# A change to a kernel

A Trainium2 kernel in raw Bass. Each change is traced through the code before it is run; then its result is given, and at the end why.

## The inputs

From the reference program:

~~~python
kernel_name = 'mk_decoder_postln_d1_seqx_r8_44c269'
~~~

The reference program's inputs, by name, type and shape:

~~~text
x: float32 [32, 64, 256]
ctx_512: float32 [32, 64, 64]
L0_attn_Wq: float32 [192, 256]
L0_attn_Wk: float32 [192, 256]
L0_attn_Wv: float32 [384, 256]
L0_attn_Wa: float32 [6, 256]
L0_attn_Wb: float32 [6, 256]
L0_attn_A_log: float32 [6]
L0_attn_dt_bias: float32 [6]
L0_attn_conv_q_w: float32 [192, 1, 4]
L0_attn_conv_k_w: float32 [192, 1, 4]
L0_attn_conv_v_w: float32 [384, 1, 4]
L0_attn_Wg: float32 [384, 256]
L0_attn_norm_w: float32 [64]
L0_attn_Wo: float32 [256, 384]
L0_xattn_q_norm_w: float32 [256]
L0_xattn_k_norm_w: float32 [64]
L0_xattn_w_out: float32 [256, 256]
L0_ffn_wa: float32 [256, 16]
L0_ffn_rg: float32 [16, 256, 128]
L0_ffn_rgb: float32 [16, 128]
L0_ffn_rw1: float32 [16, 256, 128]
L0_ffn_rb1: float32 [16, 128]
L0_ffn_rw2: float32 [16, 128, 256]
L0_ffn_rb2: float32 [16, 256]
L0_ffn_sg: float32 [2, 256, 128]
L0_ffn_sgb: float32 [2, 128]
L0_ffn_sw1: float32 [2, 256, 128]
L0_ffn_sb1: float32 [2, 128]
L0_ffn_sw2: float32 [2, 128, 256]
L0_ffn_sb2: float32 [2, 256]
~~~

## The kernel

This version passes the check below. Parts that the changes do not touch are left out, as marked.

~~~python
from contextlib import ExitStack
import numpy as np
import concourse.bass as bass
from concourse import mybir
F32 = mybir.dt.float32
BF16 = mybir.dt.bfloat16
U32 = mybir.dt.uint32
ALU = mybir.AluOpType
ACT = mybir.ActivationFunctionType
AXX = mybir.AxisListType.X
B, T, D = 32, 64, 256
NTOK = B * T
P = 128
NT = NTOK // P
KD = D // P
H, DK, DV = 6, 32, 64
HH = H // 2
KR = HH * DK
# ... lines 19 to 24 left out
NCH = 7
# ... lines 26 to 35 left out
BL = 32
# ... lines 37 to 45 left out
C_KM = C_HM + HH
# ... lines 47 to 55 left out
def constants():
# ... lines 57 to 66 left out
    c[:, C_HSEL:C_HSEL + 32] = (p // DK == a) & (a < HH) & (p < KR)
    c[:, C_HM:C_HM + HH] = p // DK == np.arange(HH)[None, :]
# ... lines 69 to 88 left out
W_NORM = W_TAP + NCH * KSZ
# ... lines 90 to 101 left out
def build(nc, xt_d, x_d, ctx_d, consts_d, row_d, col_d, wc_d, wg_d, wo_d, wout_d, wa_d, wexp_d, bias_d, out_d):
    with ExitStack() as ctx:
# ... lines 104 to 115 left out
        scores_dr = nc.dram_tensor("scores_dr", [NT, P, H * T], F32, kind="Internal").ap()
# ... lines 117 to 120 left out
        inverse_dr = nc.dram_tensor("inverse_dr", [B, 2, BL, 2, HH * BL], F32, kind="Internal").ap()
# ... lines 122 to 128 left out
        xT = sb("xT", KD * NTOK)
        xn = sb("xn", NT * D)
        arena = sb("arena", 4 * NTOK)
# ... lines 132 to 153 left out
        xT3 = xT[:].rearrange("p (k n) -> p k n", k=KD)
# ... lines 155 to 162 left out
        T_G, T_C, T_NK, T_RQ, T_A, T_B = range(6)
        stats = small[:, 6 * NT * H:7 * NT * H]
        rq_tab = small[:, 7 * NT * H:7 * NT * H + NT]
        s_cst = dma_sem("weights_and_constants_in")
        s_wg = dma_sem("gate_weights_in")
        s_wo = dma_sem("out_weights_in")
        s_xt = [dma_sem(f"xt_in{g}") for g in range(NG)]
        s_xn = dma_sem("x_and_context_in")
        s_sc_out = [dma_sem(f"scores_out{u}") for u in range(2)]
        s_blk_in = dma_sem("blocks_in")
        s_inv_out = dma_sem("inverse_out")
        s_out = [dma_sem(f"out_done{u}") for u in range(2)]
        s_pair_in = [dma_sem(f"pair_in{b}") for b in range(2)]
        s_idb = counted("dve", "bf16_masks_ready")
        s_xs = counted("pool", "group_staged")
        s_gmm = counted("pe", "gate_projected")
        s_gev = counted("act", "gate_evacuated")
        s_proj = counted("pe", "channels_projected")
        s_tap0 = counted("act", "first_tap_done")
        s_tap = counted("dve", "taps_summed")
        s_conv = counted("dve", "convolved")
        s_silu = counted("act", "channels_activated")
        s_sq = counted("pool", "squares_ready")
        s_ss = counted("pe", "square_sums_ready")
        s_ssev = counted("act", "square_sums_evacuated")
        s_sst = counted("pe", "square_sums_turned")
        s_n2 = counted("dve", "square_sums_by_token")
        s_vtr = counted("pe", "values_turned")
        s_vev = counted("act", "values_by_token")
        s_gk = counted("act", "gating_act_step")
        s_gd = counted("dve", "gating_dve_step")
        s_pw = counted("pool", "pool_weight_step")
        xs = work[:, 0:KD * GT].rearrange("p (k n) -> p k n", k=KD)
        ybuf = work[:, 1024:1024 + 4 * GT].rearrange("p (j n) -> p j n", j=4)
        vs = work[:, 3072:3072 + 3 * GT].rearrange("p (j n) -> p j n", j=3)
        sqs = work[:, 4608:4608 + 4 * GT].rearrange("p (j n) -> p j n", j=4)
        ssb = work[:, 6656:6656 + GT]
        BANK = [0, 1, 2, 3, 0, 1, 2]
        taps = colp[:, W_TAP:W_TAP + NCH * KSZ].rearrange("p (j k) -> p j k", k=KSZ)
        def bank_free(j, g):
            return NCH * g + (j - 4 if j >= 4 else min(j + 4, 6 if j < 3 else 3) - NCH if j < 3 else 3 - NCH) + 1
        kst = work[:, 0:2 * 2 * P].rearrange("p (u f n) -> p u f n", u=2, f=2)
        blk = work[:, 512:512 + 2 * 2 * 2 * HH * P].rearrange("p (u f q h n) -> p u f q h n", u=2, f=2, q=2, h=HH)
        gst = work[:, 3584:3584 + 2 * H * T].rearrange("p (u h t) -> p u h t", u=2, h=H)
        est = work[:, 4352:4352 + 2 * H * T].rearrange("p (u h t) -> p u h t", u=2, h=H)
        rst = work[:, 5120:5120 + 2 * H * T].rearrange("p (u h t) -> p u h t", u=2, h=H)
        ast = work[:, 5888:5888 + 2 * H * T].rearrange("p (u h t) -> p u h t", u=2, h=H)
        s_kst = counted("act", "keys_staged")
        s_kblk = counted("pool", "key_blocks_ready")
        s_qblk = counted("dve", "query_blocks_ready")
        s_gst = counted("pool", "decays_spread")
        s_dmm = counted("pe", "decay_sums_ready")
        s_kmm = counted("pe", "products_ready")
        s_e = counted("act", "decay_factors_ready")
# ... lines 217 to 223 stand in the diff
        tmp_p = work[:, 7512:7512 + 256].rearrange("p (h n) -> p h n", h=1)
        s_invd = counted("dve", "inversion_dve_step")
        s_invp = counted("pool", "inversion_pool_step")
        def invert(eng, sem, h0, nh, tmp):
            eng.memset(nb[:, h0:h0 + nh], 0.0).then_inc(sem, 1)
            eng.wait_ge(sem, at(1))
            for h in range(h0, h0 + nh):
                ins = eng.memset(nb_flat[:, h * BL:h * BL + (HH * BL + 1) * (BL - 1) + 1:HH * BL + 1], 1.0)
            ins.then_inc(sem, 1)
            for k, t in enumerate(range(BL - 1, 0, -1)):
                w = BL - t
                prod = tmp[:, 0:nh, 0:t * w].rearrange("p h (i c) -> p h i c", i=t)
                eng.wait_ge(sem, at(2 + 2 * k))
                eng.tensor_tensor(prod, over(rb[:, h0:h0 + nh, 0:t, t], 3, w), over(nb[:, h0:h0 + nh, t, t:BL], 2, t),
                                  ALU.mult).then_inc(sem, 1)
                eng.wait_ge(sem, at(3 + 2 * k))
                eng.tensor_tensor(nb[:, h0:h0 + nh, 0:t, t:BL], nb[:, h0:h0 + nh, 0:t, t:BL], prod,
                                  ALU.subtract).then_inc(sem, 1)
        at_s = xT[:, 0:1536].rearrange("p (b u h t) -> p b u h t", b=2, u=2, h=H)
        roff = xT[:, 1536:2304].rearrange("p (b u h t) -> p b u h t", b=2, u=2, h=H)
        n32 = xT[:, 2304:3072].rearrange("p (b u h t) -> p b u h t", b=2, u=2, h=H)
        vp = xT[:, 3072:3840].rearrange("p (u h t) -> p u h t", u=2, h=H)
        wsol = arena[:, 6144:6912].rearrange("p (u c) -> p u c", u=2)
        ysb = arena[:, 6912:7680].rearrange("p (u c) -> p u c", u=2)
        og = work[:, 7768:8536].rearrange("p (u c) -> p u c", u=2)
        osq = work[:, 8536:9304].rearrange("p (u c) -> p u c", u=2)
        ogT = work[:, 9304:10072].rearrange("p (u k n) -> p u k n", u=2, k=3)
        xr = work[:, 10072:10584].rearrange("p (u c) -> p u c", u=2)
        sgr = work[:, 10584:11352].rearrange("p (u c) -> p u c", u=2)
        ms = work[:, 11352:11364].rearrange("p (u c) -> p u c", u=2)
        rs = work[:, 11364:11376].rearrange("p (u c) -> p u c", u=2)
        bn = work[:, 11376:11388].rearrange("p (u c) -> p u c", u=2)
        mv = work[:, 11388:11392].rearrange("p (u c) -> p u c", u=2)
        sd = work[:, 11392:11394].rearrange("p (u c) -> p u c", u=2)
        rsd = work[:, 11394:11396].rearrange("p (u c) -> p u c", u=2)
        eps = work[:, 11396:11397]
        s_zero = counted("dve", "correction_banks_cleared")
        s_vp = counted("pool", "scaled_values_ready")
        s_sgr = counted("pool", "scaled_gate_ready")
        s_w0 = counted("pe", "block_solves_ready")
        s_w = counted("act", "block_solves_in_sbuf")
        s_y0 = counted("pe", "coupling_ready")
        s_y = counted("act", "coupling_in_sbuf")
        s_z = counted("pe", "correction_ready")
        s_w2 = counted("dve", "solution_ready")
        s_o = counted("pe", "attended_ready")
        s_og = counted("dve", "gated_ready")
        s_osq = counted("pool", "gated_squares_ready")
        s_ms = counted("dve", "gated_square_sums_ready")
        s_rms = counted("act", "gated_rms_ready")
        s_rr = counted("dve", "gated_scale_ready")
        s_og2 = counted("pool", "normed_ready")
        s_ot = counted("pe", "normed_turned")
# ... lines 277 to 284 left out
        kblk = arena[:, 0:4096].rearrange("p (u f h n) -> p u f h n", u=2, f=2, h=8)
        prob = arena[:, 4096:6144].rearrange("p (u f h k) -> p u f h k", u=2, f=2, h=8)
        probT = arena[:, 6144:8192].rearrange("p (u f c) -> p u f c", u=2, f=2)
# ... lines 288 to 344 left out
        hbuf = arena[:, 0:2 * GT].rearrange("p (u c) -> p u c", u=2)
        ybf = arena[:, 1024:1024 + 2 * GT].rearrange("p (u c) -> p u c", u=2)
        logitT = arena[0:E, 0:NTOK]
        wab = sb("wab", KD * E)
        brow2 = work[:, 4608:4608 + NE * D // 2].bitcast(BF16)
        def route(k):
            return arena[:, 3072 + k * NT * E:3072 + (k + 1) * NT * E].rearrange("p (n e) -> p n e", e=E)
        elog, aff, lower, pick, pick2, spare, chosen, cum, cum2, slot = (route(k) for k in range(10))
        elog_flat = arena[:, 3072:3072 + NT * E]
        best = arena[:, 5632:5632 + 8 * NT].rearrange("p (k n) -> p k n", k=8)
        w_flat = arena[:, 5632 + 5 * NT:5632 + 7 * NT]
        byexp = arena[:, 5760:5760 + 8 * E].rearrange("p (k e) -> p k e", k=8)
        by_tile = arena[:, 6468:6468 + NSLOT * E].rearrange("p (j e) -> p j e", e=E)
        expert_f = arena[:, 7236:7236 + NSLOT]
        bn3 = arena[:, 7284:7332].rearrange("p (b t c) -> p b t c", b=2, t=4)
        mv3 = arena[:, 7332:7348].rearrange("p (b t c) -> p b t c", b=2, t=4)
        sd3 = arena[:, 7348:7356].rearrange("p (b t) -> p b t", b=2)
        ri3 = arena[:, 7356:7364].rearrange("p (b t) -> p b t", b=2)
        ob = arena[:, 0:2 * 4 * D].rearrange("p (b c) -> p b c", b=2)
# ... lines 364 to 392 left out
        s_yh = counted("dve", "slot_product_ready")
        s_yt = counted("pe", "slot_product_turned")
        s_yte = counted("dve", "slot_product_turned_in_sbuf")
        s_yo = counted("pe", "slot_output_ready")
        s_yoe = counted("act", "slot_output_in_sbuf")
        s_f1 = counted("dve", "expert_rows_added")
        s_rw = dma_sem("router_weights_in")
        s_x2 = counted("dve", "second_layernorm_done")
        s_x2t = counted("pe", "tokens_turned")
        s_x2e = counted("act", "tokens_turned_in_sbuf")
        s_lg = counted("pe", "router_logits_by_expert_ready")
        s_lt = counted("act", "router_logits_by_expert_in_sbuf")
        s_lgt = counted("pe", "router_logits_turned")
        s_el = counted("act", "router_exponentials_ready")
        s_rt = counted("dve", "routing_step")
        s_h = counted("pe", "hidden_ready")
        s_ge = counted("act", "gate_branch_ready")
        s_yy = counted("dve", "hidden_product_ready")
        s_eot = counted("pe", "expert_output_tile_ready")
        s_ac = counted("dve", "expert_output_added")
        s_bn3 = counted("dve", "last_layernorm_stats_step")
        s_sd3 = counted("act", "last_layernorm_deviation_ready")
        s_ri3 = counted("dve", "last_layernorm_scale_ready")
        s_ob = counted("dve", "output_rows_ready")
        PIN = 4
        block = ctx.enter_context(nc.Block())
        @block.sync
        def _(sp):
            for v in range(W4):
                sp.sem_inc(s_yout[v], 16)
            for u in range(2):
                sp.sem_inc(s_out[u], 16)
                sp.sem_inc(s_sc_out[u], 16)
            sp.dma_start(xT3[:, :, 0:GT], xt_d.rearrange("(k p) n -> p k n", k=KD)[:, :, 0:GT]).then_inc(s_xt[0], 16)
            sp.dma_start(wg3, wg_d.rearrange("(k p) c -> p k c", k=KD)).then_inc(s_wg, 16)
            sp.dma_start(wc3, wc_d.rearrange("(k p) c -> p k c", k=KD)).then_inc(s_cst, 16)
            sp.dma_start(colp[:], col_d).then_inc(s_cst, 16)
            sp.dma_start(consts[:], consts_d).then_inc(s_cst, 16)
            sp.dma_start(rowp[:], row_d.partition_broadcast(P)).then_inc(s_cst, 16)
            for g in range(1, NG):
                sp.dma_start(xT3[:, :, g * GT:(g + 1) * GT],
                             xt_d.rearrange("(k p) n -> p k n", k=KD)[:, :, g * GT:(g + 1) * GT]).then_inc(s_xt[g], 16)
            sp.dma_start(wo3, wo_d.rearrange("(k p) c -> p k c", k=3)).then_inc(s_wo, 16)
            sp.dma_start(wout3, wout_d.rearrange("(k p) c -> p k c", k=KD)).then_inc(s_wo, 16)
            sp.dma_start(x3, x_d.rearrange("(n p) d -> p n d", p=P)).then_inc(s_xn, 16)
            sp.dma_start(ctxn[:].rearrange("p (n c) -> p n c", c=CKV),
                         ctx_d.rearrange("(n p) c -> p n c", p=P)).then_inc(s_xn, 16)
            sp.dma_start(bsp[:, 0:BPC], bias_d).then_inc(s_brow, 16)
            sp.wait_ge(s_bs, at(1))
            sp.wait_ge(s_xn, 32)
            for j in range(0, NSLOT + 2, 2):
                sp.dma_start(slots_dr[j * P:(j + 2) * P].rearrange("(t p) d -> p t d", p=P), over(zero[:], 1, 2)
                             ).then_inc(s_zero_in, 16)
            sp.wait_ge(s_bs, at(6))
# ... lines 447 to 453 stand in the diff
                    sp.dma_start(scores_dr[bass.ds(n, 1)].rearrange("n p c -> p (n c)"),
                                 rst[:, u].rearrange("p h t -> p (h t)")).then_inc(s_sc_out[u], 16)
# ... lines 456 to 469 stand in the diff
                for f in range(2):
                    p0 = 64 * r + 32 * f
                    sp.dma_start(inverse_dr[:, r, :, f, :], nb_flat[p0:p0 + 32].rearrange("p (i c) -> p i c", i=BL)
                                 ).then_inc(s_inv_out, 16)
            sp.wait_ge(s_inv_out, 16 * 4)
            with sp.Fori(0, NT // 4) as k:
                for b in range(2):
                    i = 2 * k + b
                    sp.wait_ge(s_o, at(2 * (i - 1)))
                    sp.dma_start(at_s[:, b].rearrange("p u h t -> p u (h t)"),
                                 attend_dr[bass.ds(2 * i, 2)].rearrange("n p c -> p n c")).then_inc(s_pair_in[b], 16)
                    for u in range(2):
                        sp.dma_start(roff[:, b, u], scores_dr[bass.ds(2 * i + u, 1)].rearrange(
                            "n p (h q t) -> (n p) h q t", h=H, q=2)[:, :, 1]).then_inc(s_pair_in[b], 16)
                    sp.dma_start(n32[:, b].rearrange("p u h t -> p u (h t)"),
                                 inverse_dr[bass.ds(4 * i, 4)].rearrange("(n s) r i f c -> (s r i) n (f c)", s=2)
                                 ).then_inc(s_pair_in[b], 16)
            with sp.Fori(0, NT // 2) as i:
                for u in range(2):
                    n = 2 * i + u
                    sp.wait_ge(s_vb, at(n - 1))
                    sp.wait_ge(s_invp, at(64))
                    for z in range(2):
                        sp.dma_start(vdup[64 * z:64 * z + 64, u],
                                     ctx_d.rearrange("(n s k) c -> n k s c", s=2, k=T)[bass.ds(n, 1)]
                                     .rearrange("n k s c -> (n k) s c")).then_inc(s_vin[u], 16)
            sp.wait_ge(s_og, at(NT))
            sp.wait_ge(s_rsd, at(NT))
            for e in range(0, E, 4):
                sp.dma_start(wres[:, e * EW:(e + 4) * EW].rearrange("p (e c) -> p e c", e=4),
                             wexp_d[e:e + 4].rearrange("e p c -> p e c")).then_inc(s_wr, 16)
            sp.dma_start(wsh, wexp_d[E:NE].rearrange("e p c -> p e c")).then_inc(s_rw, 16)
            sp.dma_start(wab[:].rearrange("p (k e) -> p k e", k=KD),
                         wa_d.rearrange("(k p) e -> p k e", k=KD)).then_inc(s_rw, 16)
            sp.dma_start(brow2[0:3, :], bias_dr[:, E * 2 * F:]).then_inc(s_rw, 16)
            for b in range(2):
                sp.wait_ge(s_scat[b], 16 + 16 * NT)
            def load_rows(i):
                for v in range(W4):
                    sp.wait_ge(s_xgt, at(W4 * (i - 1) + v + 1))
                    sp.dma_start(xg[:, v, :], slots_dr[bass.ds((W4 * i + v) * P, P)]).then_inc(s_xg[v], 16)
            def store_rows(i):
                for v in range(W4):
                    j = W4 * i + v
                    sp.wait_ge(s_yoe, at(j + 1))
                    sp.dma_start(expert_dr[bass.ds(j * P, P)], yob[:, v, :]).then_inc(s_yout[v], 16)
            load_rows(0)
            load_rows(1)
            with sp.Fori(0, NSLOT // W4 - 2) as i:
                load_rows(i + 2)
                store_rows(i)
            store_rows(NSLOT // W4 - 2)
            store_rows(NSLOT // W4 - 1)
            with sp.Fori(0, NT // 8) as i:
# ... lines 524 to 533 left out
        def _(pe):
# ... lines 535 to 553 left out
            def sum_and_turn(g):
# ... lines 555 to 562 left out
                for j in range(3):
                    pe.wait_ge(s_silu, at(NCH * g + 5 + j))
# ... lines 565 to 584 left out
            project_channels(0, range(NCH))
# ... lines 586 to 588 left out
            with pe.Fori(0, NG - 2) as i:
                project_channels(i + 1, range(4))
                sum_and_turn(i)
                project_channels(i + 1, range(4, NCH))
# ... lines 593 to 595 left out
            project_channels(NG - 1, range(4, NCH))
# ... lines 597 to 599 left out
            pe.wait_ge(s_conv, at(NCH * NG))
            pe.wait_ge(s_idb, at(3))
            alone(pe)
            with pe.Fori(0, NT // 2) as i:
                for u in range(2):
# ... lines 605 to 617 left out
                    for f in range(2):
                        for s in range(2):
                            mm = pe.matmul(ps[64 * s:64 * s + 64, 2 + 2 * u + f, 0:2 * HH * T],
# ... lines 621 to 708 left out
            with pe.Fori(0, NT // 4 - 1) as k:
# ... lines 710 to 783 left out
            with pe.Fori(0, NT // 2 - 2) as i:
# ... lines 785 to 889 left out
                    alone(pe)
                    pe.transpose(ps[:, 2 * v + 1, 0:P], yhb[:, v, :], ident).then_inc(s_yt, 1)
            def outputs(i, which, last=False):
                for v in range(W4):
                    j = W4 * i + v
                    e = which[v]
                    pe.wait_ge(s_yte, at(j + 1))
                    if not last:
                        pe.wait_ge(s_xge, at(j + W4 + 1))
                    alone(pe)
                    o = ps[:, 2 * v, 0:D]
                    pe.matmul(o, onesb[0:3, :], brow2[0:3, bass.ds(e * D, D)], start=True, stop=False)
                    pe.matmul(o, yTb[:, v, :], wres[:, bass.ds(e * EW + 2 * KD * F, D)],
                              start=False, stop=True).then_inc(s_yo, 1)
            turn_rows(0)
            with pe.Fori(0, NSLOT // W4 - 1) as i:
                which = hidden(i)
                turn_rows(i + 1)
                turn_products(i)
                outputs(i, which)
            which = hidden(NSLOT // W4 - 1)
            turn_products(NSLOT // W4 - 1)
            outputs(NSLOT // W4 - 1, which, last=True)
        @block.scalar
        def _(act):
            start_counts(act, "act")
            act.wait_ge(s_cst, 64)
            def keep_gates(g):
                for m in range(SPG):
                    n = SPG * g + m
                    act.wait_ge(s_gmm, at(n + 1))
                    act.activation(sg[:, bass.ds(n * HV, HV)], ps[:, 4 + m % 2, 0:HV], ACT.Silu)
                    act.activation(ab[:, bass.ds(n * 2 * H, 2 * H)], ps[:, 4 + m % 2, HV:NGATE],
                                   ACT.Copy).then_inc(s_gev, 1)
            def first_tap(g, j):
                act.wait_ge(s_proj, at(NCH * g + j + 1))
                act.wait_ge(s_silu, at(bank_free(j, g)))
                act.activation(ybuf[0:ROWS[j], BANK[j], :], ps[0:ROWS[j], BANK[j], :], ACT.Copy,
                               scale=taps[0:ROWS[j], j, KSZ - 1:KSZ]).then_inc(s_tap0, 1)
            def silu(g, j):
                act.wait_ge(s_conv, at(NCH * g + j + 1))
                if j < 4:
                    dst = arena[0:KR, bass.ds(g * GT + j * NTOK, GT)]
                else:
                    dst = vs[:, j - 4, :]
                    act.wait_ge(s_vtr, at(3 * (g - 1) + j - 3))
                act.activation(dst, ybuf[0:ROWS[j], BANK[j], :], ACT.Silu).then_inc(s_silu, 1)
            def keep_sums_values(g):
                act.wait_ge(s_ss, at(g + 1))
                act.wait_ge(s_sst, at(g))
                act.activation(ssb, ps[:, 7, :], ACT.Copy).then_inc(s_ssev, 1)
                for j in range(3):
                    act.wait_ge(s_vtr, at(3 * g + j + 1))
                    act.activation(
# ... lines 944 to 958 stand in the diff
            keep_gates(1)
            with act.Fori(0, NG - 2) as i:
                first_channels(i + 1)
                keep_sums_values(i)
                last_channels(i + 1)
                keep_gates(i + 2)
            first_channels(NG - 1)
            keep_sums_values(NG - 2)
            last_channels(NG - 1)
            keep_sums_values(NG - 1)
            a_t, b_t = tab(T_A), tab(T_B)
            act.wait_ge(s_gd, at(2))
            act.activation(a_t, a_t, ACT.Exp, scale=-1.0).then_inc(s_gk, 1)
            act.activation(b_t, ab3[:, :, H:2 * H], ACT.Exp, scale=-1.0).then_inc(s_gk, 1)
            act.activation(rowp[:, R_ALOG:R_ALOG + H], rowp[:, R_ALOG:R_ALOG + H], ACT.Exp).then_inc(s_gk, 1)
            act.wait_ge(s_gk, at(1))
            act.activation(a_t, a_t, ACT.Ln, bias=1.0).then_inc(s_gk, 1)
            act.wait_ge(s_gd, at(5))
            act.activation(tab(T_NK).rearrange("p (n h) -> p n h", h=H), n23[:, :, H:2 * H],
                           ACT.Sqrt).then_inc(s_gk, 1)
            act.activation(tab(T_RQ).rearrange("p (n h) -> p n h", h=H), n23[:, :, 0:H],
                           ACT.Sqrt, scale=float(DK)).then_inc(s_gk, 1)
            with act.Fori(0, NT // 2) as i:
                for u in range(2):
                    n = 2 * i + u
                    act.wait_ge(s_kmm, at(n - 1))
                    for f in range(2):
                        ins = act.activation(kst[0:KR, u, f, :], arena[0:KR, bass.ds(n * P + (2 + f) * NTOK, P)], ACT.Copy)
                    ins.then_inc(s_kst, 1)
                    act.wait_ge(s_dmm, at(n + 1))
                    act.wait_ge(s_as, at(n - 1))
                    act.activation(est[:, u].rearrange("p h t -> p (h t)"), ps[:, u, 0:H * T], ACT.Exp).then_inc(s_e, 1)
            act.wait_ge(s_zero, at(2))
            act.wait_ge(s_kd, at(2))
            act.activation(rk, rk, ACT.Sqrt, bias=eps, scale=1.0 / CKV).then_inc(s_ka, 1)
            act.wait_ge(s_zero, at(3))
            def keep_solves(i):
                for u in range(2):
                    n = 2 * i + u
                    act.wait_ge(s_w0, at(n + 1))
                    act.wait_ge(s_o, at(n - 1))
                    act.activation(wsol[:, u, :], ps[:, u, 0:HV], ACT.Copy).then_inc(s_w, 1)
            def keep_coupling(i):
                for u in range(2):
                    n = 2 * i + u
                    act.wait_ge(s_y0, at(n + 1))
                    act.wait_ge(s_z, at(n - 1))
                    act.activation(ysb[:, u, :], ps[:, 2 + u, 0:HV], ACT.Copy).then_inc(s_y, 1)
            def head_roots(i):
                for u in range(2):
                    n = 2 * i + u
                    act.wait_ge(s_ms, at(n + 1))
                    act.activation(ms[:, u, :], ms[:, u, :], ACT.Sqrt, bias=eps, scale=1.0 / DV).then_inc(s_rms, 1)
            def keep_heads(i):
# ... lines 1013 to 1025 left out
            with act.Fori(0, NT // 2 - 1) as i:
# ... lines 1027 to 1078 left out
            with act.Fori(0, NT // 2 - 2) as i:
# ... lines 1080 to 1139 left out
            with act.Fori(0, NSLOT // W4 - 1) as i:
# ... lines 1141 to 1145 left out
            with act.Fori(0, NT // 8) as i:
# ... lines 1147 to 1152 left out
        def _(dve):
# ... lines 1154 to 1167 left out
            def convolve(g, tiles):
                for j in tiles:
                    m = NCH * g + j
# ... lines 1171 to 1180 left out
            def keep_sums(g):
                dve.wait_ge(s_sst, at(g + 1))
                for f in range(2):
                    ins = dve.tensor_copy(
                        n2[:, bass.ds(SPG * 2 * H * g, SPG * 2 * H)].rearrange(
                            "p (m q f h) -> p m q f h", m=SPG, q=2, f=2)[:, :, :, f, :],
                        ps[:, 6, :].rearrange("p (m q f c) -> p m q f c", m=SPG, q=2, f=2)[:, :, :, f, 0:HH])
                ins.then_inc(s_n2, 1)
            convolve(0, range(NCH))
            with dve.Fori(0, NG - 1) as i:
                convolve(i + 1, range(4))
                keep_sums(i)
                convolve(i + 1, range(4, NCH))
# ... lines 1194 to 1200 left out
            dve.scalar_tensor_tensor(a_t, g_t, -1.0, g_t, ALU.mult, ALU.max).then_inc(s_gd, 1)
            dve.wait_ge(s_gd, at(2))
            dve.tensor_scalar(g_t, g_t, 0.0, None, ALU.max).then_inc(s_gd, 1)
            dve.wait_ge(s_n2, at(NG))
            dve.tensor_scalar(n2[:], n2[:], 1e-6, None, ALU.add).then_inc(s_gd, 1)
            dve.wait_ge(s_gd, at(4))
            dve.tensor_copy(c_t.rearrange("p (n h) -> p n h", h=H), n23[:, :, H:2 * H]).then_inc(s_gd, 1)
            dve.wait_ge(s_gk, at(4))
            dve.tensor_tensor(g_t, g_t, a_t, ALU.add).then_inc(s_gd, 1)
            dve.wait_ge(s_gd, at(6))
            dve.scalar_tensor_tensor(g_t, g_t, -1.0, over(rowp[:, R_ALOG:R_ALOG + H], 1, NT),
                                     ALU.mult, ALU.mult).then_inc(s_gd, 1)
            dve.scalar_tensor_tensor(c_t, b_t, 1.0, c_t, ALU.add, ALU.mult).then_inc(s_gd, 1)
            dve.wait_ge(s_gd, at(8))
            dve.reciprocal(c_t, c_t).then_inc(s_gd, 1)
            dve.wait_ge(s_gk, at(6))
            dve.reciprocal(tab(T_RQ), tab(T_RQ)).then_inc(s_gd, 1)
            dve.wait_ge(s_gd, at(9))
            def query_blocks(n, u):
                dve.wait_ge(s_kmm, at(n - 1))
                for f in range(2):
                    ins = dve.tensor_tensor(blk[0:KR, u, f, 1], over(arena[0:KR, bass.ds(n * P + f * NTOK, P)], 1, HH),
                                            over(consts[0:KR, C_HM:C_HM + HH], 2, P), ALU.mult)
                ins.then_inc(s_qblk, 1)
            def matrices(i, u):
                n = 2 * i + u
                dve.wait_ge(s_e, at(n + 1))
                dve.tensor_tensor(est[:, u], est[:, u], over(small[:, bass.ds(n * H + T_C * NT * H, H)], 2, T),
                                  ALU.mult).then_inc(s_ec, 1)
                dve.wait_ge(s_ec, at(n + 1))
                dve.wait_ge(s_kmm, at(n + 1))
                prod = ps[:, 2 + 2 * u:4 + 2 * u, 0:2 * HH * T].rearrange("p f (q c) -> p f q c", q=2)
                e2 = est[:, u].rearrange("p (f h) t -> p f (h t)", f=2)
                dve.wait_ge(s_sc_out[u], 32 * i + 16)
                dve.tensor_tensor(rst[:, u].rearrange("p (f h) t -> p f (h t)", f=2), prod[:, :, 0], e2,
                                  ALU.mult).then_inc(s_rs, 1)
                dve.tensor_tensor(ast[:, u].rearrange("p (f h) t -> p f (h t)", f=2), prod[:, :, 1], e2,
                                  ALU.mult).then_inc(s_as, 1)
            query_blocks(0, 0)
            with dve.Fori(0, NT // 2 - 1) as i:
                for u in range(2):
                    query_blocks(2 * i + u + 1, 1 - u)
                    matrices(i, u)
            query_blocks(NT - 1, 1)
            matrices(NT // 2 - 1, 0)
            matrices(NT // 2 - 1, 1)
            dve.wait_ge(s_xn, 32)
            dve.memset(eps, 1e-5).then_inc(s_zero, 1)
            dve.memset(eps16, HD * 1e-5).then_inc(s_zero, 1)
            dve.tensor_tensor(ksq, ctxn[:], ctxn[:], ALU.mult).then_inc(s_kd, 1)
            dve.wait_ge(s_kd, at(1))
            dve.tensor_reduce(rk, ksq.rearrange("p (n c) -> p n c", c=CKV), AXX, ALU.add).then_inc(s_kd, 1)
            dve.wait_ge(s_ka, at(1))
# ... lines 1254 to 1260 stand in the diff
            dve.wait_ge(s_xn, 32)
            def finish_solution(i):
                for u in range(2):
                    n = 2 * i + u
                    dve.wait_ge(s_z, at(n + 1))
                    dve.tensor_tensor(wsol[:, u, :], wsol[:, u, :], ps[:, 4 + u, 0:HV], ALU.subtract).then_inc(s_w2, 1)
            def gate_values(i):
                for u in range(2):
                    n = 2 * i + u
                    dve.wait_ge(s_o, at(n + 1))
                    dve.wait_ge(s_sgr, at(n + 1))
                    dve.wait_ge(s_ot, at(n - 1))
                    dve.tensor_tensor(og[:, u, :], ps[:, 6 + u, 0:HV], sgr[:, u, :], ALU.mult).then_inc(s_og, 1)
            def head_squares(i):
                for u in range(2):
                    n = 2 * i + u
                    dve.wait_ge(s_osq, at(n + 1))
                    dve.wait_ge(s_rr, at(n - 1))
                    dve.tensor_reduce(ms[:, u, :], osq[:, u, :].rearrange("p (h t) -> p h t", h=H), AXX,
                                      ALU.add).then_inc(s_ms, 1)
            def head_scales(i):
                for u in range(2):
                    n = 2 * i + u
                    dve.wait_ge(s_rms, at(n + 1))
                    dve.wait_ge(s_og2, at(n - 1))
                    dve.reciprocal(rs[:, u, :], ms[:, u, :]).then_inc(s_rr, 1)
            def add_residual(i):
                for u in range(2):
                    n = 2 * i + u
                    dve.wait_ge(s_xo, at(n + 1))
                    dve.wait_ge(s_x1, at(n - 1))
                    dve.tensor_tensor(xr[:, u, :], ps[:, u, 0:D], xn[:, bass.ds(n * D, D)], ALU.add).then_inc(s_xr, 1)
            def row_moments(i):
                for u in range(2):
                    n = 2 * i + u
                    dve.wait_ge(s_xr, at(n + 1))
                    dve.wait_ge(s_sd, at(n - 1))
                    dve.bn_stats(bn[:, u, :], xr[:, u, :]).then_inc(s_bn, 1)
                    dve.wait_ge(s_bn, at(2 * n + 1))
                    alone(dve)
                    dve.bn_aggr(mv[:, u, :], bn[:, u, :]).then_inc(s_bn, 1)
            def norm_rows(i):
                for u in range(2):
                    n = 2 * i + u
                    dve.wait_ge(s_sd, at(n + 1))
                    dve.reciprocal(rsd[:, u, :], sd[:, u, :]).then_inc(s_rsd, 1)
                    dve.wait_ge(s_rsd, at(n + 1))
                    dve.tensor_scalar(xn[:, bass.ds(n * D, D)], xr[:, u, :], mv[:, u, 0:1], rsd[:, u, :],
                                      ALU.subtract, ALU.mult).then_inc(s_x1, 1)
                    dve.scalar_tensor_tensor(rq_tab[:, bass.ds(n, 1)], mv[:, u, 1:2], rsd[:, u, :], rsd[:, u, :],
                                             ALU.mult, ALU.mult).then_inc(s_rq, 1)
            finish_solution(0)
            gate_values(0)
            head_squares(0)
            head_scales(0)
            with dve.Fori(0, NT // 2 - 1) as i:
# ... lines 1317 to 1367 left out
            with dve.Fori(0, NT // 2 - 1) as i:
# ... lines 1369 to 1465 left out
            with dve.Fori(0, NSLOT // W4) as i:
# ... lines 1467 to 1500 left out
            with dve.Fori(0, NT // 8) as i:
# ... lines 1502 to 1506 left out
        def _(pool):
            start_counts(pool, "pool")
            def stage_group(g):
                pool.wait_ge(s_gmm, at(SPG * g))
                pool.tensor_copy(xs, xT3[:, :, bass.ds(g * GT, GT)]).then_inc(s_xs, 1)
            def square_channels(g):
                for j in range(4):
                    pool.wait_ge(s_silu, at(NCH * g + j + 1))
                    pool.wait_ge(s_ss, at(g))
                    src = arena[0:KR, bass.ds(g * GT + j * NTOK, GT)]
                    pool.tensor_tensor(sqs[0:KR, j, :], src, src, ALU.mult).then_inc(s_sq, 1)
            pool.wait_ge(s_xt[0], 16)
            stage_group(0)
            for g in range(1, NG):
                pool.wait_ge(s_xt[g], 16)
            with pool.Fori(0, NG - 1) as i:
                stage_group(i + 1)
                square_channels(i)
            square_channels(NG - 1)
            pool.wait_ge(s_cst, 64)
            pool.wait_ge(s_wo, 32)
            pool.tensor_scalar(wo[:], wo[:], colp[:, W_NORM:W_NORM + 1], None, ALU.mult).then_inc(s_pw, 1)
            pool.wait_ge(s_bs, at(1))
            for b in range(2):
                pool.dma_start(slots_dr[(NSLOT + 2 + b) * P:(NSLOT + 3 + b) * P], zero[:]).then_inc(s_scat[b], 16)
            pool.wait_ge(s_gd, at(9))
            pool.wait_ge(s_ss, at(NG))
            with pool.Fori(0, NT // 2) as i:
                for u in range(2):
                    n = 2 * i + u
                    pool.wait_ge(s_dmm, at(n - 1))
                    pool.tensor_tensor(gst[:, u], over(small[:, bass.ds(n * H + T_G * NT * H, H)], 2, T),
                                       over(tmask, 1, H), ALU.mult).then_inc(s_gst, 1)
                    pool.wait_ge(s_kmm, at(n - 1))
                    for f in range(2):
                        ins = pool.tensor_tensor(blk[0:KR, u, f, 0],
                                                 over(arena[0:KR, bass.ds(n * P + (2 + f) * NTOK, P)], 1, HH),
                                                 over(consts[0:KR, C_HM:C_HM + HH], 2, P), ALU.mult)
                    ins.then_inc(s_kblk, 1)
            def turned(ins):
                ins.then_inc(s_kp, 1)
            for w0, nh, (cosw, sinw) in ((R_QN, NH, rope_q), (R_KN, NKV, rope_k)):
                w = rowp[:, w0:w0 + nh * HD]
                turned(pool.tensor_tensor(cosw.rearrange("p (h c) -> p h c", h=nh), w.rearrange("p (h c) -> p h c", h=nh),
                                          over(consts[:, C_COS:C_COS + HD], 1, nh), ALU.mult))
                for z in range(2):
                    turned(pool.tensor_tensor(sinw.rearrange(halves, h=nh, z=2)[:, :, z],
                                              w.rearrange(halves, h=nh, z=2)[:, :, 1 - z],
                                              over(consts[:, C_SIN + 8 * z:C_SIN + 8 * z + 8], 1, nh), ALU.mult))
            pool.wait_ge(s_kp, at(6))
            pool.wait_ge(s_kd, at(4))
            turned(pool.tensor_tensor(kt1.rearrange("p (n c) -> p n c", c=CKV), ctx3, over(rope_k[0], 1, NT), ALU.mult))
            for h in range(NKV):
                for z in range(2):
                    a, b = HD * h + 8 * z, HD * h + 8 * (1 - z)
                    turned(pool.tensor_tensor(kt2.rearrange("p (n c) -> p n c", c=CKV)[:, :, a:a + 8], ctx3[:, :, b:b + 8],
# ... lines 1563 to 1569 stand in the diff
                    n = 2 * i + u
                    pool.wait_ge(s_w0, at(n - 1))
                    pool.tensor_tensor(vp[:, u], vt[:, bass.ds(n * HV, HV)].rearrange("p (h t) -> p h t", h=H),
                                       over(small[:, bass.ds(n * H + T_NK * NT * H, H)], 2, DV), ALU.mult).then_inc(s_vp, 1)
            def scale_gate(i):
                for u in range(2):
                    n = 2 * i + u
                    pool.wait_ge(s_og, at(n - 1))
                    pool.tensor_tensor(sgr[:, u, :].rearrange("p (h t) -> p h t", h=H),
                                       sg[:, bass.ds(n * HV, HV)].rearrange("p (h t) -> p h t", h=H),
                                       over(small[:, bass.ds(n * H + T_RQ * NT * H, H)], 2, DV), ALU.mult).then_inc(s_sgr, 1)
            def square_heads(i):
                for u in range(2):
                    n = 2 * i + u
                    pool.wait_ge(s_og, at(n + 1))
                    pool.wait_ge(s_ms, at(n - 1))
                    pool.tensor_tensor(osq[:, u, :], og[:, u, :], og[:, u, :], ALU.mult).then_inc(s_osq, 1)
            def norm_heads(i):
                for u in range(2):
                    n = 2 * i + u
                    pool.wait_ge(s_rr, at(n + 1))
                    o3 = og[:, u, :].rearrange("p (h t) -> p h t", h=H)
                    pool.wait_ge(s_osq, at(n + 1))
                    pool.tensor_tensor(o3, o3, over(rs[:, u, :], 2, DV), ALU.mult).then_inc(s_og2, 1)
            scale_values(0)
            scale_gate(0)
            with pool.Fori(0, NT // 2 - 1) as i:
                scale_values(i + 1)
                square_heads(i)
                norm_heads(i)
                scale_gate(i + 1)
            square_heads(NT // 2 - 1)
            norm_heads(NT // 2 - 1)
            pool.wait_ge(s_kp, at(16))
            def rotate_queries(i):
                for u in range(2):
                    n = 2 * i + u
                    pool.wait_ge(s_kqt, at(n - 1))
                    pool.wait_ge(s_x1, at(n + 1))
                    row = xn[:, bass.ds(n * D, D)]
                    pool.tensor_tensor(qt1[:, u, :], row, rope_q[0], ALU.mult)
                    for z in range(2):
                        ins = pool.tensor_tensor(qt2[:, u, :].rearrange(halves, h=NH, z=2)[:, :, z],
                                                 row.rearrange(halves, h=NH, z=2)[:, :, 1 - z],
                                                 rope_q[1].rearrange(halves, h=NH, z=2)[:, :, z], ALU.mult)
                        ins.then_inc(s_qr, 1)
                    pool.wait_ge(s_qr, at(3 * n + 2))
                    pool.tensor_tensor(qr[:, u, :], qt1[:, u, :], qt2[:, u, :], ALU.add).then_inc(s_qr, 1)
            def block_keys(i):
                for u in range(2):
                    n = 2 * i + u
                    pool.wait_ge(s_kqe, at(n + 1))
                    pool.wait_ge(s_sc, at(2 * (n - 1)))
                    for f in range(2):
# ... lines 1624 to 1639 left out
            with pool.Fori(0, NT // 2 - 1) as i:
# ... lines 1641 to 1646 left out
            with pool.Fori(0, NT // 8) as i:
# ... lines 1648 to 1660 left out
            with pool.Fori(0, NT // 8) as i:
# ... lines 1662 to 1672 left out
def kernel(**inputs):
# ... lines 1674 to 1682 left out
    for j in range(NCH):
# ... lines 1684 to 1710 left out
    return r.results[0]["out_dram"].reshape(B, T, D)
~~~

## The check

Each version is built for the chip and then run in the instruction-level simulator with its race detector on. The run must end, and the outputs must be finite and agree with the reference within bounds. A version can fail by a data race, a semaphore race, a deadlock, NaN or inf, wrong values, a read of memory that it has not written, or a refusal by the build. The simulator fills memory that was never written with NaN and refuses most reads of bytes that still belong to an earlier tile.

## Change 1, to the kernel above

~~~diff
--- before.py
+++ after.py
@@ -217,7 +217,7 @@
         s_ec = counted("dve", "weighted_factors_ready")
         s_rs = counted("dve", "system_ready")
         s_as = counted("dve", "attention_ready")
-        rb = arena[:, 0:HH * BL * BL].rearrange("p (h i t) -> p h i t", h=HH, i=BL)
+        rb = xT[:, 0:HH * BL * BL].rearrange("p (h i t) -> p h i t", h=HH, i=BL)
         nb_flat = arena[:, HH * BL * BL:2 * HH * BL * BL]
         nb = nb_flat.rearrange("p (i h t) -> p h i t", h=HH, i=BL)
         tmp_d = work[:, 7000:7000 + 2 * 256].rearrange("p (h n) -> p h n", h=2)
@@ -447,7 +447,8 @@
             sp.dma_start(bias_dr.rearrange("k (p c) -> p k c", p=P), bsb[:].rearrange("p (k c) -> p k c", k=3)).then_inc(s_brow, 16)
             sp.wait_ge(s_brow, 32)
             sp.dma_start(brow[0:3, :], bias_dr[:, 0:E * 2 * F]).then_inc(s_brow, 16)
-            with sp.Fori(0, NT // 2) as i:
+            rows = scores_dr.rearrange("n (s r i) (f h q t) -> r f q (n s) h i t", s=2, r=2, f=2, h=HH, q=2)
+            def store_matrices(i):
                 for u in range(2):
                     n = 2 * i + u
                     sp.wait_ge(s_rs, at(n + 1))
@@ -456,14 +457,21 @@
                     sp.wait_ge(s_as, at(n + 1))
                     sp.dma_start(attend_dr[bass.ds(n, 1)].rearrange("n p c -> p (n c)"),
                                  ast[:, u].rearrange("p h t -> p (h t)")).then_inc(s_sc_out[u], 16)
-            for u in range(2):
-                sp.wait_ge(s_sc_out[u], 32 * (NT // 2) + 16)
-            rows = scores_dr.rearrange("n (s r i) (f h q t) -> r f q (n s) h i t", s=2, r=2, f=2, h=HH, q=2)
-            for r in range(2):
-                for f in range(2):
-                    p0 = 64 * r + 32 * f
-                    for h in range(HH):
-                        sp.dma_start(rb[p0:p0 + 32, h], rows[r, f, r, :, h]).then_inc(s_blk_in, 16)
+            def load_blocks(b0, b1):
+                for u in range(2):
+                    sp.wait_ge(s_sc_out[u], b1 // 2 * 16 + 16)
+                for r in range(2):
+                    for f in range(2):
+                        p0 = 64 * r + 32 * f
+                        for h in range(HH):
+                            sp.dma_start(rb[p0 + b0:p0 + b1, h], rows[r, f, r, b0:b1, h]).then_inc(s_blk_in, 16)
+            CUT = 3 * NT // 8
+            with sp.Fori(0, CUT) as i:
+                store_matrices(i)
+            load_blocks(0, 4 * CUT)
+            with sp.Fori(0, NT // 2 - CUT) as i:
+                store_matrices(i + CUT)
+            load_blocks(4 * CUT, B)
             sp.wait_ge(s_invd, at(64))
             sp.wait_ge(s_invp, at(64))
             for r in range(2):
@@ -944,15 +952,14 @@
                         vt[:, bass.ds(SPG * HV * g, SPG * HV)].rearrange("p (m c) -> p m c", m=SPG)[:, :, j * P:(j + 1) * P],
                         ps[:, 6, :].rearrange("p (m c) -> p m c", m=SPG), ACT.Copy).then_inc(s_vev, 1)
             def first_channels(g):
-                first_tap(g, 0)
-                for j in range(1, 4):
+                for j in range(4):
                     first_tap(g, j)
-                    silu(g, j - 1)
             def last_channels(g):
                 for j in range(4, NCH):
+                    silu(g, j - 4)
                     first_tap(g, j)
-                    silu(g, j - 1)
-                silu(g, NCH - 1)
+                for j in range(NCH - 4, NCH):
+                    silu(g, j)
             keep_gates(0)
             first_channels(0)
             last_channels(0)
@@ -1254,7 +1261,7 @@
             dve.reciprocal(rk, rk).then_inc(s_kd, 1)
             dve.wait_ge(s_kd, at(3))
             dve.tensor_tensor(ctx3, ctx3, over(rk, 2, CKV), ALU.mult).then_inc(s_kd, 1)
-            dve.wait_ge(s_blk_in, 16 * 12)
+            dve.wait_ge(s_blk_in, 2 * 16 * 12)
             invert(dve, s_invd, 0, 2, tmp_d)
             dve.wait_ge(s_as, at(NT))
             dve.memset(ps[:, 4:6, :], 0.0).then_inc(s_zero, 1)
@@ -1563,7 +1570,7 @@
                                               over(rope_k[1][:, a:a + 8], 1, NT), ALU.mult))
             pool.wait_ge(s_kp, at(15))
             turned(pool.tensor_tensor(krope[:], kt1, kt2, ALU.add))
-            pool.wait_ge(s_blk_in, 16 * 12)
+            pool.wait_ge(s_blk_in, 2 * 16 * 12)
             invert(pool, s_invp, 2, 1, tmp_p)
             def scale_values(i):
                 for u in range(2):
~~~

### Trace

1. The hunks, in order.
- `rb` moves from `arena[:, 0:3072]` to `xT[:, 0:3072]` (HH*BL*BL = 3·32·32). `nb_flat` stays at arena 3072:6144.
- SP: `rows` is defined earlier, and the store loop body becomes `store_matrices(i)`.
- SP: the twelve block loads become `load_blocks(b0, b1)`, called twice, with CUT = 3·16//8 = 6. This touches `s_sc_out`, `s_blk_in`, `scores_dr` and `rb`.
- ACT: `first_channels` and `last_channels` reorder `first_tap` and `silu`. This touches `ybuf`, PSUM banks 0-3, `s_tap0` and `s_silu`.
- DVE and Pool: the `s_blk_in` threshold goes from 192 to 384.

2. Store coverage. B = 32 and T = 64 give NTOK = 2048 and NT = 16. The first loop runs i = 0..5, so n = 0..11. The second runs i = 0,1 with `store_matrices(i + CUT)`: i = 6,7, so n = 12..15. All 16 tiles are stored once. The thresholds `s_rs, at(n + 1)` and `s_as, at(n + 1)` follow the same n, and offsets on a loop variable are already used in `load_rows(i + 2)`.

3. Does the first `load_blocks(0, 24)` read DRAM rows not yet landed? `rows` merges (n s), two sequences per tile, so b 0..23 is n 0..11, exactly what six trips stored. Each trip adds 32 to each `s_sc_out[u]` above the initial 16, so after six trips the full count is 208. The wait is 24//2·16+16 = 208. No later store has been issued on that semaphore, so no other DMA can fill the count. The Trainium skill's DMA page says that only the full increment means the data landed, and that is what is awaited. The second call waits 32//2·16+16 = 272 = 32·8+16, and covers n 12..15. Closed.

4. Shapes of the loads. `rb[p0:p0 + 24, h]` is [24, 32, 32] and `rows[r, f, r, 0:24, h]` is [24, 32, 32]. The (n s) merge is valid because the s stride is 64·384 and the n stride is twice that. The second call writes partitions p0+24..p0+31. With p0 in {0, 32, 64, 96} and h in 0..2, all 128 partitions of 3072 columns are written. Partition moves stay in dim 0. Closed.

5. `s_blk_in` gets 12 increments of 16 per call, twice, so 384. Both consumers wait `2 * 16 * 12` = 384, the total. No partial value is used, so loads completing out of order cannot satisfy a wait early. Closed.

6. Can the SP wait between the loops deadlock? DVE's `matrices(6, u)` waits `s_sc_out[u], 32 * i + 16` = 208, which the six completed store trips supply. SP's wait depends only on its own stores. `load_blocks` waits for nothing DVE has yet to do. Closed.

7. Are older users of xT finished when trip 6's loads write it? xT is filled by the `s_xt` DMAs, all waited for by Pool before its staging loop. `stage_group` reads xT and feeds PE through `s_xs`. PE's gate and channel projections precede its matrix loop, which starts after `pe.wait_ge(s_conv, at(NCH * NG))`. SP's `s_rs` wait follows DVE's `s_kmm` wait, and `s_kmm` is on PE matmuls later in that in-order stream; the skill's TensorE page says that matmuls complete in program order. The old xT reads are therefore ordered before the block writes.

8. Are later users of xT ordered after the inversion? `at_s` (0:1536), `roff` (1536:2304) and `n32` (2304:3072) overlap `rb` exactly. SP writes them after `sp.wait_ge(s_invd, at(64))` and `sp.wait_ge(s_invp, at(64))`. Each invert issues 2 + 2·31 = 64 increments, the last after its final read of `rb`. `vp` starts at 3072, just beyond `rb`, so Pool may write it while DVE is still inverting. Closed.

9. Other names that could sit in xT while `rb` is filled early: `ksq`, `kt1`, `kt2`, `rope_q`, `rope_k` and the bias staging. Their definitions are in left-out lines. DVE writes `ksq` and Pool writes `kt1` before the inversion, so an alias into columns 0:3072 would collide. No printed line puts any of them there; this cannot be decided further.

10. `nb` overlays conv outputs in arena. Its first write is the memset after the wait on 384, which requires the 272 waits and therefore every `s_as` store. All key and query readers for n ≤ 15 precede those products. Keeping `rb` off the arena is what makes the early loads safe for the key and query columns still being read. In `invert`, `rb` and `nb` both start at partition 0, so DVE's two SBUF inputs share a quadrant. Closed.

11. ACT order within a group is now tap 0,1,2,3; silu 0, tap 4; silu 1, tap 5; silu 2, tap 6; silu 3,4,5,6. Both counts still rise in channel order, so consumers' numbers such as `NCH * g + j + 1` keep their meaning. `range(NCH - 4, NCH)` is 3..6, so none is lost or repeated.

12. Does a tap wait for a silu placed after it? For g = 1: `bank_free(0,1)` = 7+4−7+1 = 5, `bank_free(1,1)` = 6, `bank_free(2,1)` = 7 and `bank_free(3,1)` = 7+3−7+1 = 4. All fall within group 0's seven. `bank_free(4,1)` = 8 is silu 0 of group 1, issued just before; taps 5 and 6 need 9 and 10, likewise. The `ybuf` reuse is guarded by these waits.

13. `keep_sums_values(i)` now comes before silu 0..2 of group i+1. It waits for `s_ss` and `s_vtr` of group i. PE's `sum_and_turn(i)` uses `s_silu, at(NCH * g + 5 + j)` with g = i, and Pool's `square_channels(i)` uses group i. All group i silus end in the previous `last_channels`. `silu(g, 4)` waits `s_vtr` at 3(g−1)+1, produced by `sum_and_turn(g−1)`, which PE issues before `project_channels(g, range(4, NCH))`. No printed cycle. The bodies of `convolve` and `project_channels` are partly left out.

14. Weighing: the counts, ranges and orders agree everywhere printed. The riskiest new access is the early DMA write into `xT[:, 0:3072]`. Its past is closed by the `s_rs`/`s_kmm` chain and its future by `sp.wait_ge(s_invd, at(64))` and `sp.wait_ge(s_invp, at(64))`. The remaining doubt is a scratch tile aliased into xT in unprinted lines, which would show as a data race. The forecast is a pass.

Verdict before the run: it passes the check (chance of passing: 80 in 100).

### Result

The version passed the check.

## Why change 1 passed

A near version failed with a data race:

~~~text
RaceCondition: Single-core race (core 0)
WRITE(arena) without proper synchronization with prior op READ(arena) which is DVE instruction #174, but this WRITE is only synchronized with DVE instructions through #173. The current op is SDMA packets on HWDGE queue of SP (qSPDynamicHW) engines 0,1,2,3,4,5,6,7,8,9,10,11 (#66 on engine 0).
Prior Instruction I-4154 : DVE TensorTensor out=[dt.float32@work_set+2432:[[12288, 96], [1, 384]]] in=[dt.float32@arena_set:R[DVE_tmp_4161][[8192, 96], [0, 3], [1, 128]], dt.float32@consts_set+480:[[893, 96], [1, 3], [0, 128]]] op=AluOpType.mult 
[cut]
~~~

From that version to this one:

~~~diff
--- before.py
+++ after.py
@@ -218,5 +218,5 @@
         s_rs = counted("dve", "system_ready")
         s_as = counted("dve", "attention_ready")
-        rb = arena[:, 0:HH * BL * BL].rearrange("p (h i t) -> p h i t", h=HH, i=BL)
+        rb = xT[:, 0:HH * BL * BL].rearrange("p (h i t) -> p h i t", h=HH, i=BL)
         nb_flat = arena[:, HH * BL * BL:2 * HH * BL * BL]
         nb = nb_flat.rearrange("p (i h t) -> p h i t", h=HH, i=BL)
~~~

The easiest place to break is the first `load_blocks(0, 4 * CUT)`, issued with 12 of 16 tiles stored while DVE still builds query blocks. The line that keeps it right is `rb = xT[:, 0:HH * BL * BL]...`. xT's group staging and projections end before the matrix loop. Its next printed users in those columns, `at_s`, `roff` and `n32`, are loaded only after SP waits for `s_invd` and `s_invp` at 64.

In the near version `rb` is arena 0:3072. `query_blocks` reads arena at `n * P + f * NTOK`, so the f = 0 reads of tiles 12 to 15 cover columns 1536 to 2047, inside `rb`. DVE issues `query_blocks(12, 0)` before the products of tile 11, and `query_blocks(13, 1)` after them. SP's chain to the early load ends at tile 11, so nothing orders it with the read for tile 13.

The message fits: output `work_set+2432` is `blk` with u = 1, f = 0, q = 1, and the writer uses 12 engines, as 24 partitions give. The tile is held in a register, so 13 is likely rather than named.

The original kernel also had `rb` in the arena, protected by the wait for `32 * (NT // 2) + 16` before any load. The deciding rule, that a write must be ordered after earlier reads, comes from the message.

The trace in hindsight. The forecast was right. Steps 7, 8 and 10 decided it: xT's old readers are finished, its new users in columns 0:3072 wait for both inversions, and `rb` off the arena spares query columns still being read.

Step 10 is false in "safe for the key and query columns": early loads into arena 0:3072 could reach only query columns, since key reads start at `(2+f)*NTOK`, that is 4096.

Steps 7, 9 and 13 leaned on left-out lines: the PE projections, the scratch definitions, and `convolve` with `project_channels`. The pass settles, for the simulator, the doubt about scratch aliased into xT and the ACT reorder. Neither was run on a chip.

To carry over. When a load is moved ahead of the end of a producing loop, list what the remaining trips still read in the destination's columns, since waiting for the loaded data's own stores does not order those reads.
